# A change to a kernel

A Trainium2 kernel in raw Bass. Each change is traced through the code before it is run; then its result is given, and at the end why.

## The inputs

From the reference program:

~~~python
kernel_name = 'mk_macaron_d2_jaxref_r8_f95d7f'
~~~

The reference program's inputs, by name, type and shape:

~~~text
L0_attn_x: float32 [32, 256, 128]
L0_attn_Wq: float32 [128, 128]
L0_attn_bq: float32 [128]
L0_attn_Wd: float32 [128, 32]
L0_attn_bd: float32 [32]
L0_attn_Wu: float32 [32, 256]
L0_attn_bu: float32 [256]
L0_attn_Wo: float32 [128, 128]
L0_attn_bo: float32 [128]
L0_ffn_weight: float32 [128, 128]
L0_ffn_aux_weight1: float32 [128, 128]
L0_ffn_aux_weight2: float32 [128, 128]
L0_ffn_bias: float32 [128]
L1_attn_Q: float32 [64, 128, 16]
L1_attn_K: float32 [64, 128, 16]
L1_attn_V: float32 [64, 128, 16]
L1_attn_W: float32 [128, 64, 16]
L1_ffn_w_freq_real: float32 [128, 128]
L1_ffn_w_freq_imag: float32 [128, 128]
L1_ffn_bias: float32 [128]
~~~

## The kernel

This version passes the check below. Parts that the changes do not touch are left out, as marked.

~~~python
import concourse.bass as bass
import numpy as np
from concourse import mybir
from contextlib import ExitStack
F32 = mybir.dt.float32
F32R = mybir.dt.float32r
BF16 = mybir.dt.bfloat16
ALU = mybir.AluOpType
ACT = mybir.ActivationFunctionType
AX = mybir.AxisListType
B, T, D = 32, 256, 128
P = 128
TILES = B * T // P
BT = T // P
G = 16
GT = TILES // G
GB = B // G
GW = GT * D
H0, R = 16, 32
E0 = D // H0
H, DQ, DV = 16, 64, 64
PAIRS = H // 2
EPS = 1e-5
Z_EPS = 1e-6
MASKED = -3.0e38
SCORE_SCALE = 1.0 / D
OUT_SCALE = 1.0 / H
LEAD = 5
class Count:
    def __init__(self, i, step=1, base=0):
        self.i, self.step, self.base = i, step, base
    def __add__(self, n):
        return Count(self.i, self.step, self.base + n)
    __radd__ = __add__
    def __sub__(self, n):
        return self + -n
    def __mul__(self, n):
        return Count(self.i, self.step * n, self.base * n)
    __rmul__ = __mul__
def count(n):
    return n.i * n.step + n.base if isinstance(n, Count) else n
def phases(eng, plan, early={}):
    def turn(stages, t):
        for lead, f in stages:
            if 0 <= t + lead < G:
                f(t + lead, (t + lead) % 2)
    last = (G - LEAD) // 2
    before = []
# ... lines 49 to 61 left out
        before = stages
    for t in range(G - LEAD, G):
        turn(before, t)
def batches(eng, batch):
    batch(0, 0, first=True)
    batch(1, 1)
    with eng.bass.Fori(1, B // 2 - 1, engines=[eng.engine], head_slot={eng.engine: 0}) as i:
        for j in range(2):
            batch(Count(i, 2, j), j)
    batch(B - 2, 0)
    batch(B - 1, 1, last=True)
def has_batch(b):
    return isinstance(b, Count) or b < B
def above_0(n):
    return isinstance(n, Count) or n > 0
def build(nc, x, Wq, bq, Wd, bd, Wu, bu, Wo, bo, W1, W2, W3, ffn_bias, Q, K, V, W, w_re, w_im, fft_bias, dft, out):
    ctx = ExitStack()
    with ctx:
        def sb(name, shape, dt=F32):
            return ctx.enter_context(nc.sbuf_tensor(name, shape, dt))
        def sem(name):
            return ctx.enter_context(nc.semaphore(name))
# ... lines 84 to 93 left out
        FFN_B, FFT_B, BO_B, KV_B = 0, D, 2 * D, 3 * D
# ... lines 95 to 114 left out
        pause = sb("pause", [P, 7])
        z_bst = sb("z_bst", [P, BT, 6]); z_mv = sb("z_mv", [P, BT, 2]); z_veps = sb("z_veps", [P, BT])
        z_rstd = sb("z_rstd", [P, BT]); z_xn = sb("z_xn", [P, BT * D]); z_xT = sb("z_xT", [P, T])
        xn = sb("xn", [P, 2, GW])
        xT = sb("xT", [P, 2, GW])
# ... lines 120 to 132 left out
        pT = sb("pT", [P, 2, 2, 3, P])
        vv = space[:, 0:2 * BT * H * DV].rearrange("p (r t n) -> p r t n", r=2, t=BT)
        y_ring = space[:, 2 * BT * H * DV:]
        yT = y_ring.rearrange("p (r a t) -> p r a t", r=2, a=PAIRS)
        ps = ctx.enter_context(nc.psum_tensor("ps", [P, 8, 512], F32))
# ... lines 138 to 151 left out
        s_done = sem("s_done"); max_ready = sem("max_ready"); exp_ready = sem("exp_ready")
        rinv_ready = sem("rinv_ready"); pn_ready = sem("pn_ready"); pt_done = sem("pt_done")
        pTa_ready = sem("pTa_ready"); pTb_ready = sem("pTb_ready")
        pv_done = sem("pv_done"); y_ready = sem("y_ready")
        v_done = sem("v_done"); v_ready = sem("v_ready"); w_done = sem("w_done")
        xhi_ready = sem("xhi_ready"); xlo_ready = sem("xlo_ready")
        z_stats_done = sem("z_stats_done"); z_mv_ready = sem("z_mv_ready"); z_veps_ready = sem("z_veps_ready")
        z_rstd_ready = sem("z_rstd_ready"); z_xn_ready = sem("z_xn_ready"); z_tr_done = sem("z_tr_done")
        z_xT_ready = sem("z_xT_ready"); out_ready = sem("out_ready"); out_done = sem("out_done")
        block = ctx.enter_context(nc.Block())
        FFN_LOADS, SMALL_LOADS, BIAS_LOADS = 3, 9, 4
        X_LOADS = (0, 2, 5, G)
        def xg(g, t=0, n=GT):
            return x_all[:, bass.ds(count(g * GW + t * D), n * D)]
        def xb(b, t=0, n=BT):
            return x_all[:, bass.ds(count(b * (BT * D) + t * D), n * D)]
        LIN_Q, LIN_KV, LIN_C, LIN_N, LIN_O = 1, 2, 4, 5, 7
        kv = ps[:, LIN_KV:LIN_KV + 2, :].rearrange("p b (t n) -> p (b t) n", n=2 * P)
        num_den = ps[:, LIN_N:LIN_N + 2, :].rearrange("p b (t n) -> p (b t) n", n=2 * P)
        BANK_OUT = 5
        def y_turned(g):
            return LIN_O if isinstance(g, int) and g == G - 1 else 0
        V_BANKS, W_BANKS = (4, 7), (0, 6)
        BANK_QK, BANK_S, BANK_X, BANK_T, BANK_Y = 0, 1, 5, 6, 7
        FIRST_V_BANKS = (BANK_X, BANK_T)
        FFN1, LIN, FFN2, SPEC1 = range(4)
        SOFT = 4 * G
        ACT_TILES = {FFN1: 2, LIN: 3, FFN2: 2, SPEC1: 2}
        X_TURN, LN_TURN, W_TURN, V_TURN, Z_TURN = 2, 4, 3, 6, 6
        def pr_of(p):
            return 0 if p % 2 == 0 else 1 + p % PAIRS // 2 % 2
        W_STEPS = ((0, 6), (6, 12), (12, 16))
        QK_SCALES = (SCORE_SCALE, 1.0)
        @block.sync
        def _(sp):
            def tiles_of(a, b0, b1):
                return a[b0:b1].rearrange("b (t p) d -> p (b t) d", p=P)
            for k, w in enumerate((W1, W2, W3)):
                sp.dma_start(w123_s[:, k, :], w).then_inc(in_ffn, 16)
            for loaded, g0, g1 in zip(in_x, X_LOADS, X_LOADS[1:]):
                if g0 == X_LOADS[2]:
                    for dst, src in ((bd_s[:], bd.unsqueeze(1)), (wd_s[:], Wd), (wu_s[:], Wu), (wq_s[:], Wq), (wo_s[:], Wo),
                                     (wre_s[:], w_re), (wim_s[:], w_im), (dft_s[:].rearrange("p a d -> p (a d)"), dft)):
                        sp.dma_start(dst, src).then_inc(in_small, 16)
                sp.dma_start(x_all[:, g0 * GW:g1 * GW].rearrange("p (t d) -> p t d", d=D), tiles_of(x, g0 * GB, g1 * GB)).then_inc(loaded, 16)
            sp.dma_start(q_raw, Q.rearrange("q d h -> q (d h)")).then_inc(in_qk, 16)
            sp.dma_start(k_raw, K.rearrange("q d h -> q (d h)")).then_inc(in_qk, 16)
            sp.dma_start(v_raw, V.rearrange("q d h -> q (d h)")).then_inc(in_vw, 16)
            sp.dma_start(w_raw, W.rearrange("d v h -> d (v h)")).then_inc(in_vw, 16)
            with sp.Fori(0, G) as i:
                g = Count(i)
                sp.wait_ge(out_ready, count(GB * g + GB))
                sp.dma_start(out[bass.ds(count(g * GB), GB)].rearrange("b (t p) d -> p (b t) d", p=P),
                             xg(g).rearrange("p (t d) -> p t d", d=D)).then_inc(out_done, 16)
            sp.wait_ge(out_done, 16 * G)
        @block.gpsimd
        def _(pool):
# ... lines 209 to 215 left out
            nc.gpsimd.memset(vones[:], 1.0)
            pool.wait_ge(pool_step, 3)
            nc.gpsimd.affine_select(out=ident[:], in_=ident[:], compare_op=ALU.not_equal, fill=1.0, base=0,
                                    pattern=[[-1, P]], channel_multiplier=1).then_inc(pool_const, 1)
# ... lines 220 to 222 left out
            nc.gpsimd.affine_select(out=hm, in_=hm, compare_op=ALU.is_ge, fill=0.0, base=0,
                                    pattern=[[0, GB], [-E0, H0], [0, E0]], channel_multiplier=1).then_inc(pool_step, 1)
            pool.wait_ge(pool_step, 4)
            nc.gpsimd.affine_select(out=hm, in_=hm, compare_op=ALU.is_ge, fill=0.0, base=E0 - 1,
                                    pattern=[[0, GB], [E0, H0], [0, E0]], channel_multiplier=-1).then_inc(pool_const, 1)
            POOL0 = 4
            def inv_std(n, j, w):
                pool.wait_ge(mv_ready, count(n + 1))
                if above_0(n - 1):
                    pool.wait_ge(xn_ready, count(n - 1))
                if w == GT and above_0(n - 1):
                    pool.wait_ge(xn_act_ready, count(n - 1))
                if w == GT:
                    nc.gpsimd.tensor_tensor(neg_mean[:, j, :], mv[:, j, :, 0], minus_1[:], ALU.mult).then_inc(neg_mean_ready, 1)
                nc.gpsimd.tensor_tensor(veps[:, j, 0:w], mv[:, j, 0:w, 1], eps_t[:, 0:w], ALU.add).then_inc(pool_step, 1)
                pool.wait_ge(pool_step, count(n + (POOL0 + 1)))
                nc.gpsimd.tensor_tensor(rstd[:, j, 0:w], veps[:, j, 0:w], half_neg[:, 0:w], ALU.pow).then_inc(rstd_ready, 1)
                if w == GT:
                    pool.wait_ge(rstd_ready, count(n + 1))
                    pool.wait_ge(neg_mean_ready, count(n + 1))
                    nc.gpsimd.tensor_tensor(shift[:, j, :], neg_mean[:, j, :], rstd[:, j, :], ALU.mult).then_inc(shift_ready, 1)
            def g_inv_std(phase):
                return lambda g, j: inv_std(g + phase * G, j, GT)
            phases(pool, [[(5, g_inv_std(phase))] for phase in (FFN1, LIN, FFN2, SPEC1)])
            def scale_probs(n, j, buf):
                pool.wait_ge(rinv_ready, count(n + 1))
                r = rinv[:, j, :].rearrange("p (h q) -> p h q", h=2)
                nc.gpsimd.tensor_tensor(pr[:, buf, :, 0, :], pr[:, buf, :, 0, :],
                                        r[:, :, 0:1].to_broadcast([P, 2, P]), ALU.mult)
                nc.gpsimd.tensor_tensor(pr[:, buf, :, 1:3, :].rearrange("p h b k -> p h (b k)"),
                                        pr[:, buf, :, 1:3, :].rearrange("p h b k -> p h (b k)"),
                                        r[:, :, 1:2].to_broadcast([P, 2, 2 * P]), ALU.mult).then_inc(pn_ready, 1)
            pool.wait_ge(in_vw, 32)
            nc.gpsimd.tensor_copy(w_heads.rearrange("d (h v) -> d h v", h=H),
                                  w_raw.rearrange("d (v h) -> d h v", h=H)).then_inc(w_heads_ready, 1)
            def z_inv_std(b):
                pool.wait_ge(z_mv_ready, count(b + 1))
                if above_0(b):
                    pool.wait_ge(z_xn_ready, count(b))
                nc.gpsimd.tensor_tensor(z_veps[:], z_mv[:, :, 1], eps_t[:, 0:BT], ALU.add).then_inc(z_veps_ready, 1)
                pool.wait_ge(z_veps_ready, count(b + 1))
                nc.gpsimd.tensor_tensor(z_rstd[:], z_veps[:], half_neg[:, 0:BT], ALU.pow).then_inc(z_rstd_ready, 1)
            inv_std(SOFT, 0, BT)
            inv_std(SOFT + 1, 1, BT)
            def batch(b, jb, first=False, last=False):
                for p in range(PAIRS):
                    scale_probs(b * PAIRS + p, p % 2, pr_of(p))
                    if p == LN_TURN and has_batch(b + 2):
                        inv_std(b + (SOFT + 2), jb, BT)
                    if p == Z_TURN and not first:
                        z_inv_std(b - 1)
            batches(pool, batch)
            z_inv_std(B - 1)
        @block.vector
        def _(dve):
            nc.vector.memset(bias_bf[:], 0.0)
            nc.vector.memset(kvrow[:], 0.0)
            steps = [0]
            def rowstep(ins):
                steps[0] += 1
                ins.then_inc(su_row, 1)
                dve.wait_ge(su_row, count(steps[0]))
            def split(cur, at, n):
                for part in range(3):
                    piece = bias_bf[32 * part:32 * part + 1, at:at + n]
                    rowstep(nc.vector.tensor_copy(piece, cur))
                    if part < 2:
                        nxt = rest[:, part, 0:n]
                        rowstep(nc.vector.tensor_copy(nxt, piece))
                        rowstep(nc.vector.tensor_tensor(nxt, cur, nxt, ALU.subtract))
                        cur = nxt
            def bias_parts():
                dve.wait_ge(in_bias, 16 * BIAS_LOADS)
                rowstep(nc.vector.tensor_scalar(rows[:, FFT_B:FFT_B + D], rows[:, FFT_B:FFT_B + D], 0.5, None, ALU.mult))
                split(rows[:, 0:3 * D], 0, 3 * D)
                nc.vector.memset(kvrow[:, 0:1], 0.0).then_inc(bias_ready, 1)
            def bias_of_keys_values():
                dve.wait_ge(su_ev, 5)
                nc.vector.tensor_tensor(wkv_lo[:], ps[:, 4, 0:2 * D], wkv_hi[:].bitcast(F32), ALU.subtract)
                nc.vector.tensor_tensor(wq_lo[:], wq_s[:], wq_hi[:].bitcast(F32), ALU.subtract).then_inc(wlin_ready, 1)
                dve.wait_ge(su_pe, 5)
                bu_kv = rows[0:1, KV_B:KV_B + 2 * D].rearrange("p (h s e) -> p s h e", s=2, e=E0)
# ... lines 305 to 322 left out
            def normalise(n, xs, w, j):
                dve.wait_ge(rstd_ready, count(n + 1))
                if above_0(n - 1):
                    dve.wait_ge(tr_done, count(n - 1))
                for t in range(w):
                    last = nc.vector.tensor_scalar(xn[:, j, t * D:(t + 1) * D], xs(t), mv[:, j, t, 0:1],
                                                   rstd[:, j, t:t + 1], ALU.subtract, ALU.mult)
                last.then_inc(xn_ready, 1)
            def g_stats(phase):
                def f(g, j):
                    if phase == FFN1 and isinstance(g, int) and g in X_LOADS:
                        dve.wait_ge(in_x[X_LOADS.index(g)], 16)
                    stats(g + phase * G, lambda t: xg(g, t, 1), GT, j, 0 if phase == FFN1 else g + ((phase - 1) * G + 1))
                return f
            def g_norm(phase):
                return lambda g, j: normalise(g + phase * G, lambda t: xg(g, t, 1), GT - ACT_TILES[phase], j)
            def add_tanh(k):
                def f(g, j):
                    dve.wait_ge(th_ready, count(g + (k * G + 1)))
                    nc.vector.scalar_tensor_tensor(out=xg(g), in0=th[:, j, :], scalar=0.5, in1=xg(g),
                                                   op0=ALU.mult, op1=ALU.add).then_inc(x_ready, 1)
                return f
            def add_bank(done, base, bank):
                def f(g, j):
                    dve.wait_ge(done, count(g + (base + 1)))
                    nc.vector.tensor_tensor(xg(g), ps[:, bank(j), :], xg(g), ALU.add).then_inc(x_ready, 1)
                return f
            def phi_k(g, j):
                dve.wait_ge(v0_ready, count(g + 1))
                if above_0(g):
                    dve.wait_ge(ctx_done, count(g))
                nc.vector.scalar_tensor_tensor(out=phk[:], in0=ek[:], scalar=1.0, in1=kv[:, :, 0:P],
                                               op0=ALU.min, op1=ALU.max).then_inc(phk_ready, 1)
            def phi_q(g, j):
                dve.wait_ge(eq_ready, count(g + 1))
                if above_0(g - 1):
                    dve.wait_ge(nd_done, count(g - 1))
                nc.vector.scalar_tensor_tensor(out=phq[:, j, :], in0=eq[:], scalar=1.0, in1=rq[:],
                                               op0=ALU.min, op1=ALU.add).then_inc(phq_ready, 1)
            def x_lin_low(g, j):
                dve.wait_ge(xT_ready, count(g + (G + 1)))
                if isinstance(g, Count) or g >= 2:
                    dve.wait_ge(q_done, count(g - 1))
                    dve.wait_ge(kv_done, count(g - 1))
                nc.vector.tensor_tensor(xl_lo[:, j, :], ps[:, 0, :], xl_hi[:, j, :].bitcast(F32), ALU.subtract).then_inc(xllo_ready, 1)
            def context_mask(g, j):
                dve.wait_ge(ctx_done, count(g + 1))
                if above_0(g):
                    dve.wait_ge(nd_done, count(g))
                c = ps[:, LIN_C, :].rearrange("p (b n) -> p b n", b=GB)
                nc.vector.tensor_tensor(cbd[:, :, 0:P], c[:, :, 0:P], head_mask[:], ALU.mult)
                nc.vector.tensor_tensor(cbd[:, :, P:], head_mask[:].rearrange("p b (h e) -> p b h e", e=E0)[:, :, :, 0],
                                        c[:, :, P:P + 1].to_broadcast([P, GB, H0]), ALU.mult).then_inc(cbd_ready, 1)
            def z_and_y(g, j):
                dve.wait_ge(nd_done, count(g + 1))
                nc.vector.tensor_scalar(den[:], num_den[:, :, P:P + H0], Z_EPS, None, ALU.add).then_inc(den_ready, 1)
                dve.wait_ge(den_ready, count(g + 1))
                nc.vector.reciprocal(zr[:], den[:]).then_inc(zr_ready, 1)
                dve.wait_ge(zr_ready, count(g + 1))
                if above_0(g):
                    dve.wait_ge(y0t_done, count(g))
                nc.vector.tensor_tensor(y0[:].rearrange("p t (h e) -> p t h e", e=E0),
                                        num_den[:, :, 0:P].rearrange("p t (h e) -> p t h e", e=E0),
                                        zr[:].unsqueeze(3).to_broadcast([P, GT, H0, E0]), ALU.mult).then_inc(y0_ready, 1)
            phases(dve, [[(3, g_norm(FFN1)), (5, g_stats(FFN1)), (0, add_tanh(0))],
                         [(1, context_mask), (1, phi_q), (4, g_norm(LIN)), (5, g_stats(LIN)), (3, x_lin_low), (2, phi_k), (1, z_and_y),
                          (0, add_bank(mm_done, G, lambda j: LIN_O))],
                         [(3, g_norm(FFN2)), (5, g_stats(FFN2)), (0, add_tanh(1))],
                         [(3, g_norm(SPEC1)), (5, g_stats(SPEC1)), (0, add_bank(mm_done, 3 * G, lambda j: BANK_OUT + j))]],
                   early={-2: bias_parts, 1: bias_of_keys_values})
            def ln_soft_stats(b, j):
                stats(b + SOFT, lambda t: xb(b, t, 1), BT, j, 4 * G)
            def ln_soft_norm(b, j):
                normalise(b + SOFT, lambda t: xb(b, t, 1), BT, j)
            def x_low(b, j):
                dve.wait_ge(xhi_ready, count(b + 1))
                nc.vector.tensor_tensor(x_lo[:, j, :], ps[:, BANK_X, 0:T], x_hi[:, j, :].bitcast(F32), ALU.subtract).then_inc(xlo_ready, 1)
            def qk_low(n, j):
                dve.wait_ge(qkhi_ready, count(n + 1))
                if above_0(2 * n - 2):
                    dve.wait_ge(s_done, count(2 * n - 2))
                nc.vector.tensor_tensor(qk_lo[:, j], qk_raw[:, P:] if j == 0 else ps[:, BANK_QK, P:],
                                        qk_hi[:, j].bitcast(F32), ALU.subtract).then_inc(qklo_ready, 1)
            def mask_scores(n, j):
                if above_0(2 * n - 2):
                    dve.wait_ge(exp_ready, count(2 * n - 2))
                for h in range(2):
                    dve.wait_ge(s_done, count(2 * n + (1 + h)))
                    nc.vector.memset(pause[:, 2 * j + h:2 * j + h + 1], 0.0)
                    for qt in range(2):
                        w = (qt + 1) * P
                        o = ps[:, BANK_S + 2 * j + h, qt * P:qt * P + w]
                        last = nc.vector.tensor_tensor_reduce(o, o, mask[:, T - w:T], -1.0, -MASKED, ALU.add, ALU.min,
                                                              neg_max[:, j, 2 * h + qt:2 * h + qt + 1])
                    last.then_inc(max_ready, 1)
            def inv_sum(n, j):
                dve.wait_ge(exp_ready, count(2 * n + 2))
                if above_0(n - 1):
                    dve.wait_ge(pn_ready, count(n - 1))
                nc.vector.reciprocal(rinv[:, j, :], rsum[:, j, :]).then_inc(rinv_ready, 1)
            def probs_T(n, j):
                dve.wait_ge(pt_done, count(n + 1))
                if above_0(n - 1):
                    dve.wait_ge(pv_done, count(n - 1))
                nc.vector.tensor_copy(pT[:, j].rearrange("p h b q -> p (h b q)")[:, 0:512],
                                      ps[:, BANK_T, :]).then_inc(pTa_ready, 1)
            def add_z(b, w_after=None):
                dve.wait_ge(w_done, count(b + 1 if w_after is None else w_after))
                nc.vector.tensor_tensor(xb(b), ps[:, BANK_X, 0:BT * D], xb(b), ALU.add).then_inc(x_ready, 1)
            def add_spectral(b, w_after):
                dve.wait_ge(w_done, count(w_after))
                nc.vector.tensor_tensor(xb(b), ps[:, BANK_X, BT * D:], xb(b), ALU.add).then_inc(out_ready, 1)
            def z_stats(b):
                dve.wait_ge(x_ready, count(b + (SOFT + 1)))
                nc.vector.memset(pause[:, 6:7], 0.0)
                for t in range(BT):
                    last = nc.vector.bn_stats(z_bst[:, t, :], xb(b, t, 1))
                last.then_inc(z_stats_done, 1)
                dve.wait_ge(z_stats_done, count(b + 1))
                nc.vector.memset(pause[:, 5:6], 0.0)
                for t in range(BT):
                    last = nc.vector.bn_aggr(z_mv[:, t, :], z_bst[:, t, :])
                last.then_inc(z_mv_ready, 1)
            def z_norm(b):
                dve.wait_ge(z_rstd_ready, count(b + 1))
                if above_0(b):
                    dve.wait_ge(z_tr_done, count(b))
                for t in range(BT):
                    last = nc.vector.tensor_scalar(z_xn[:, t * D:(t + 1) * D], xb(b, t, 1), z_mv[:, t, 0:1],
                                                   z_rstd[:, t:t + 1], ALU.subtract, ALU.mult)
                last.then_inc(z_xn_ready, 1)
            def qk_weights_low():
                for i in range(4):
                    dve.wait_ge(su_hi, count(i + 1))
                    at = slice(512 * (i % 2), 512 * (i % 2) + 512)
                    nc.vector.scalar_tensor_tensor(out=wqk_lo[:, i // 2, at], in0=ps[:, i, :], scalar=QK_SCALES[i // 2],
                                                   in1=wqk_hi[:, i // 2, at].bitcast(F32),
                                                   op0=ALU.mult, op1=ALU.subtract).then_inc(su_lo, 1)
            def v_low():
                for i in range(2):
                    dve.wait_ge(su_hi, count(4 + i + 1))
                    nc.vector.tensor_tensor(v_lo[:, 512 * i:512 * i + 512], ps[:, V_BANKS[i], :],
                                            v_hi[:, 512 * i:512 * i + 512].bitcast(F32), ALU.subtract).then_inc(su_lo, 1)
            ln_soft_stats(0, 0)
            ln_soft_norm(0, 0)
            ln_soft_stats(1, 1)
            qk_weights_low()
            x_low(0, 0)
            v_low()
            ln_soft_norm(1, 1)
            qk_low(0, 0)
            qk_low(1, 1)
            mask_scores(0, 0)
            mask_scores(1, 1)
            def batch(b, jb, first=False, last=False):
                for p in range(0, PAIRS, 2):
                    n = b * PAIRS + p
                    inv_sum(n, 0)
                    if p == 0 and above_0(b - 1):
                        z_norm(b - 2)
                    if p == LN_TURN and has_batch(b + 2):
                        ln_soft_stats(b + 2, jb)
                    if p == Z_TURN and not first:
                        z_stats(b - 1)
                    if p == X_TURN and not last:
                        x_low(b + 1, 1 - jb)
                    if not (first and p == 0):
                        probs_T(n - 1, 1)
                    if not (last and p == PAIRS - 2):
                        qk_low(n + 2, 0)
                    if p + 1 == LN_TURN + 3 and has_batch(b + 2):
                        ln_soft_norm(b + 2, jb)
                    if not (last and p == PAIRS - 2):
                        qk_low(n + 3, 1)
                    if p + 1 == W_TURN + 2 and not first:
                        add_z(b - 1)
                        if above_0(b - 1):
                            add_spectral(b - 2, b)
                    probs_T(n, 0)
                    inv_sum(n + 1, 1)
                    if not (last and p == PAIRS - 2):
                        mask_scores(n + 2, 0)
                        mask_scores(n + 3, 1)
            batches(dve, batch)
            z_norm(B - 2)
            probs_T(B * PAIRS - 1, 1)
            add_spectral(B - 2, B)
            add_z(B - 1, B + 1)
            z_stats(B - 1)
            z_norm(B - 1)
            add_spectral(B - 1, B + 2)
        @block.scalar
        def _(act):
            for done, dst, src in ((in_bias, rows[:, FFN_B:FFN_B + D], ffn_bias.unsqueeze(0)), (in_small, bq_col[:], bq.unsqueeze(1)),
                                   (in_bias, rows[:, FFT_B:FFT_B + D], fft_bias.unsqueeze(0)),
                                   (in_bias, rows[:, BO_B:BO_B + D], bo.unsqueeze(0)), (in_bias, rows[:, KV_B:KV_B + 2 * D], bu.unsqueeze(0))):
                act.dma_start(dst, src).then_inc(done, 16)
            act.wait_ge(su_pe, 1)
            nc.scalar.copy(wt_s[:, 0:2, :].rearrange("p a d -> p (a d)"), ps[:, 0, 0:2 * D]).then_inc(su_ev, 1)
            act.wait_ge(su_pe, 2)
            nc.scalar.copy(w23[:], ps[:, 2, 0:D]).then_inc(su_ev, 1)
            act.wait_ge(su_pe, 3)
            nc.scalar.copy(wc[:], ps[:, 3, 0:D]).then_inc(su_ev, 1)
            def small_out():
                act.wait_ge(su_pe, 4)
                nc.scalar.copy(wt_s[0:R, 2, :], ps[0:R, 2, 0:D])
                nc.scalar.copy(abT[:, 0, :], ps[:, 3, 0:D])
                nc.scalar.mul(abT[:, 1, :], ps[:, 3, D:2 * D], -1.0).then_inc(su_ev, 1)
                act.wait_ge(su_pe, 5)
                nc.scalar.copy(wkv_hi[:], ps[:, 4, 0:2 * D])
                nc.scalar.copy(wq_hi[:], wq_s[:])
                nc.scalar.mul(circ[:], ps[:, 2, D:2 * D], 0.5 / D).then_inc(su_ev, 1)
            def qk_weights_high():
                for i in range(4):
                    act.wait_ge(su_pe, count(6 + i))
                    nc.scalar.mul(wqk_hi[:, i // 2, 512 * (i % 2):512 * (i % 2) + 512], ps[:, i, :], QK_SCALES[i // 2]).then_inc(su_hi, 1)
            def v_high():
                for i in range(2):
                    act.wait_ge(su_pe, count(10 + i))
                    nc.scalar.copy(v_hi[:, 512 * i:512 * i + 512], ps[:, V_BANKS[i], :]).then_inc(su_hi, 1)
            def w_out():
                for i in range(2):
                    act.wait_ge(su_pe, count(12 + i))
                    nc.scalar.mul(wz[:, 4 * i:4 * i + 4, :].rearrange("p h d -> p (h d)"), ps[:, W_BANKS[i], :], OUT_SCALE).then_inc(su_ev, 1)
            def act_norm(phase):
# ... lines 548 to 572 left out
            def tanh(phase, k):
                def f(g, j):
                    act.wait_ge(mm_done, count(g + (phase * G + 1)))
                    if above_0(g + (phase * G - 1)):
                        act.wait_ge(x_ready, count(g + (phase * G - 1)))
                    nc.scalar.activation(th[:, j, :], ps[:, BANK_OUT + j, :], ACT.Tanh).then_inc(th_ready, 1)
                return f
            def exp_k(g, j):
                act.wait_ge(kv_done, count(g + 1))
                if above_0(g):
                    act.wait_ge(phk_ready, count(g))
                nc.scalar.activation(ek[:], kv[:, :, 0:P], ACT.Exp, bias=-1.0).then_inc(ek_ready, 1)
            def values_lin(g, j):
                if above_0(g):
                    act.wait_ge(ctx_done, count(g))
                nc.scalar.copy(vones[:, :, 0:P], kv[:, :, P:2 * P]).then_inc(v0_ready, 1)
            def exp_q(g, j):
                act.wait_ge(q_done, count(g + 1))
                if above_0(g):
                    act.wait_ge(phq_ready, count(g))
                nc.scalar.activation(eq[:], ps[:, LIN_Q, :], ACT.Exp, bias=bq_col[:])
                nc.scalar.activation(rq[:], ps[:, LIN_Q, :], ACT.Relu, bias=bq_col[:]).then_inc(eq_ready, 1)
            def y0T_out(g, j):
                act.wait_ge(y0t_done, count(g + 1))
                act.wait_ge(mm_done, count(g + G))
                nc.scalar.copy(yT0[:], ps[:, y_turned(g), :]).then_inc(yT0_ready, 1)
            phases(act, [[(2, xT_out(FFN1)), (3, act_norm(FFN1)), (1, tanh(FFN1, 0))],
# ... lines 600 to 602 left out
                   early={0: small_out})
            def x_high(b, j):
                act.wait_ge(tr_done, count(b + (SOFT + 1)))
                if above_0(2 * PAIRS * (b - 1)):
                    act.wait_ge(s_done, count(2 * PAIRS * (b - 1)))
                nc.scalar.copy(x_hi[:, j, :], ps[:, BANK_X, 0:T]).then_inc(xhi_ready, 1)
            def qk_whole(n):
                act.wait_ge(qk_done, count(n + 1))
                if above_0(n - 1):
                    act.wait_ge(qklo_ready, count(n - 1))
                    act.wait_ge(s_done, count(2 * n - 2))
                nc.scalar.copy(qk_raw[:], ps[:, BANK_QK, :]).then_inc(qk_out, 1)
            def qk_high_even(n, evens):
                act.wait_ge(qk_out, count(evens))
                if above_0(2 * n - 2):
                    act.wait_ge(s_done, count(2 * n - 2))
                nc.scalar.copy(qk_hi[:, 0], qk_raw[:, P:]).then_inc(qkhi_ready, 1)
            def qk_high_odd(n):
                act.wait_ge(qk_done, count(n + 1))
                if above_0(2 * n - 2):
                    act.wait_ge(s_done, count(2 * n - 2))
                nc.scalar.copy(qk_odd[:], ps[:, BANK_QK, :].rearrange("p (s k) -> p s k", s=2)[:, :, 0:P])
                nc.scalar.copy(qk_hi[:, 1], ps[:, BANK_QK, P:]).then_inc(qkhi_ready, 1)
            def exp_head(n, j, h, buf):
                act.wait_ge(max_ready, count(2 * n + (1 + h)))
                if h == 0:
                    kept = n - 1 if buf == 0 else n - 3
                    if above_0(kept):
                        act.wait_ge(pt_done, count(kept))
                    if above_0(n - 1):
                        act.wait_ge(rinv_ready, count(n - 1))
                for qt in range(2):
                    w = (qt + 1) * P
                    at = 2 * h + qt
                    dst = pr[:, buf, h, 0, :] if qt == 0 else pr[:, buf, h, 1:3, :].rearrange("p b k -> p (b k)")
                    last = nc.scalar.activation(dst, ps[:, BANK_S + 2 * j + h, qt * P:qt * P + w], ACT.Exp,
                                                bias=neg_max[:, j, at:at + 1], scale=-1.0, accum_out=rsum[:, j, at:at + 1])
                last.then_inc(exp_ready, 1)
            def probs_T(n, j):
                act.wait_ge(pt_done, count(n + 1))
                if above_0(n - 1):
                    act.wait_ge(pv_done, count(n - 1))
                nc.scalar.copy(pT[:, j].rearrange("p h b q -> p (h b q)")[:, 512:768], ps[:, BANK_Y, j * T:(j + 1) * T]).then_inc(pTb_ready, 1)
            def values_out(b, j, c, bank=BANK_X):
                act.wait_ge(v_done, count(4 * b + (c + 1)))
                if c == 0:
                    if above_0(PAIRS * (b - 1)):
                        act.wait_ge(pv_done, count(PAIRS * (b - 1)))
                nc.scalar.copy(vv[:, j, c % 2, 512 * (c // 2):512 * (c // 2) + 512], ps[:, bank, :]).then_inc(v_ready, 1)
            def y_out(b, jb, p, first=False):
                act.wait_ge(pv_done, count(b * PAIRS + p))
                if p == 1 and above_0(b - 1):
                    act.wait_ge(w_done, count(b - 1))
                at = jb * PAIRS + p - 1
                if at > 0:
                    nc.scalar.copy(y_ring[:, (at - 1) * T:(at + 1) * T], ps[:, BANK_Y, :]).then_inc(y_ready, 1)
                else:
                    if not first:
                        nc.scalar.copy(yT[:, 1, PAIRS - 1, :], ps[:, BANK_Y, 0:T])
                    nc.scalar.copy(yT[:, 0, 0, :], ps[:, BANK_Y, T:2 * T]).then_inc(y_ready, 1)
            def last_y_out():
                act.wait_ge(pv_done, B * PAIRS)
                nc.scalar.copy(yT[:, 1, PAIRS - 1, :], ps[:, BANK_Y, 0:T]).then_inc(y_ready, 1)
            def z_xT_out(b, w_after=None):
                act.wait_ge(z_tr_done, count(b + 1))
                if above_0(b):
                    act.wait_ge(w_done, count(b + 1 if w_after is None else w_after))
                nc.scalar.copy(z_xT[:], ps[:, BANK_X, T:2 * T]).then_inc(z_xT_ready, 1)
            qk_weights_high()
            x_high(0, 0)
            v_high()
            w_out()
            qk_whole(0)
            qk_high_even(0, 1)
            for c in range(2):
                values_out(0, 0, c, FIRST_V_BANKS[c])
            qk_high_odd(1)
            exp_head(0, 0, 0, 0)
            exp_head(0, 0, 1, 0)
            def batch(b, jb, first=False, last=False):
                for p in range(0, PAIRS, 2):
                    n = b * PAIRS + p
                    if p > 0:
                        y_out(b, jb, p - 1, first)
                    elif not first:
                        y_out(b - 1, 1 - jb, PAIRS - 1)
                    if not (last and p == PAIRS - 2):
                        qk_whole(n + 2)
                    if p == 0:
                        values_out(b, jb, 2)
                    if p == X_TURN and above_0(b - 1):
                        z_xT_out(b - 2)
                    if p == X_TURN and not last:
                        x_high(b + 1, 1 - jb)
                    if p == V_TURN and not last:
                        values_out(b + 1, 1 - jb, 0)
                    if not (last and p == PAIRS - 2):
                        qk_high_even(n + 2, b * (PAIRS // 2) + (p // 2 + 2))
                    exp_head(n + 1, 1, 0, pr_of(p + 1))
                    if not (first and p == 0):
                        probs_T(n - 1, 1)
                    if not (last and p == PAIRS - 2):
                        qk_high_odd(n + 3)
                    exp_head(n + 1, 1, 1, pr_of(p + 1))
                    if p == 0:
                        values_out(b, jb, 3)
                    if p == V_TURN and not last:
                        values_out(b + 1, 1 - jb, 1)
                    probs_T(n, 0)
                    if not (last and p == PAIRS - 2):
                        exp_head(n + 2, 0, 0, 0)
                        exp_head(n + 2, 0, 1, 0)
            batches(act, batch)
            y_out(B - 1, 1, PAIRS - 1)
            z_xT_out(B - 2)
            probs_T(B * PAIRS - 1, 1)
            last_y_out()
            z_xT_out(B - 1, B + 1)
        @block.tensor
        def _(pe):
            mm, tr = nc.tensor.matmul, nc.tensor.transpose
            wu_kv = wu_s[:].rearrange("r (h s e) -> r s h e", s=2, e=E0)
            pe.wait_ge(pool_const, 3)
            pe.wait_ge(in_ffn, 16 * FFN_LOADS)
            tr(ps[:, 0, 0:D], w123_s[:, 0, :], ident[:])
            tr(ps[:, 0, D:2 * D], w123_s[:, 1, :], ident[:]).then_inc(su_pe, 1)
            pe.wait_ge(su_ev, 1)
            mm(ps[:, 2, 0:D], wt_s[:, 1, :], w123_s[:, 2, :], start=True, stop=True).then_inc(su_pe, 1)
            pe.wait_ge(su_ev, 2)
            mm(ps[:, 3, 0:D], wt_s[:, 0, :], w23[:], start=True, stop=True).then_inc(su_pe, 1)
            pe.wait_ge(su_ev, 3)
# ... lines 734 to 748 left out
            def qk_weights():
                pe.wait_ge(in_qk, 32)
                for i in range(4):
                    raw = (q_raw, k_raw)[i // 2].rearrange("q (d h) -> q h d", h=H)
                    for h in range(H // 2):
                        last = tr(ps[:, i, h * DQ:(h + 1) * DQ], raw[:, (i % 2) * (H // 2) + h, :], ident[0:DQ, 0:DQ])
                    last.then_inc(su_pe, 1)
            def v_weights():
                pe.wait_ge(in_vw, 32)
                v_h = v_raw.rearrange("v (d h) -> v h d", h=H)
                for h in range(H):
                    last = tr(ps[:, V_BANKS[h // 8], (h % 8) * DV:(h % 8 + 1) * DV], v_h[:, h, :], ident[0:DV, 0:DV])
                    if h % 8 == 7:
                        last.then_inc(su_pe, 1)
            def out_weights():
                pe.wait_ge(w_heads_ready, 1)
                pe.wait_ge(su_lo, 1)
                for p in range(PAIRS):
                    last = tr(ps[:, W_BANKS[p // 4], (p % 4) * D:(p % 4 + 1) * D], w_heads[:, p * P:(p + 1) * P], ident[:])
                    if p % 4 == 3:
                        last.then_inc(su_pe, 1)
# ... lines 770 to 792 left out
            def bias_rows(at, n):
                return bias_bf[:, at:at + n].unsqueeze(1).to_broadcast([P, 512 // n, n])
# ... lines 795 to 830 left out
            def queries(g, j):
                if above_0(g):
                    pe.wait_ge(eq_ready, count(g))
                o = ps[:, LIN_Q, :]
                mm(o, wq_hi[:], xl_hi[:, j, :], start=True, stop=False, skip_group_check=True)
                mm(o, wq_hi[:], xl_lo[:, j, :], start=False, stop=False, skip_group_check=True)
                mm(o, wq_lo[:], xl_hi[:, j, :], start=False, stop=True, skip_group_check=True).then_inc(q_done, 1)
# ... lines 838 to 875 left out
            phases(pe, [[(2, transpose(FFN1)), (1, product(FFN1, wc[:], FFN_B, th_ready, 0))],
# ... lines 877 to 880 left out
                   early={0: small_products})
            def x_transpose(b, j):
                pe.wait_ge(xn_ready, count(b + (SOFT + 1)))
                for t in range(BT):
                    last = tr(ps[:, BANK_X, t * P:(t + 1) * P], xn[:, j, t * D:(t + 1) * D], ident[:])
                last.then_inc(tr_done, 1)
            def qk_product(n, p, jb, j):
# ... lines 888 to 909 left out
            def probs_transpose(n, j, buf, y_calls):
                pe.wait_ge(pn_ready, count(n + 1))
                if above_0(n):
                    pe.wait_ge(pTa_ready, count(n))
                for k in range(6):
                    if k == 4 and above_0(n):
                        pe.wait_ge(pTb_ready, count(n))
                        pe.wait_ge(y_ready, count(y_calls))
                    to = ps[:, BANK_T, k * P:(k + 1) * P] if k < 4 else ps[:, BANK_Y, j * T + (k - 4) * P:j * T + (k - 3) * P]
                    last = tr(to, pr[:, buf, k // 3, k % 3, :], ident[:])
                last.then_inc(pt_done, 1)
            def values(b, j, c, bank=BANK_X):
                at = slice(512 * (c // 2), 512 * (c // 2) + 512)
                tok = slice((c % 2) * P, (c % 2 + 1) * P)
                mm(ps[:, bank, :], x_hi[:, j, tok], v_hi[:, at], start=True, stop=False, skip_group_check=True)
                mm(ps[:, bank, :], x_hi[:, j, tok], v_lo[:, at], start=False, stop=False, skip_group_check=True)
                mm(ps[:, bank, :], x_lo[:, j, tok], v_hi[:, at], start=False, stop=True, skip_group_check=True).then_inc(v_done, 1)
            def products(n, p, jb, j, half):
                pe.wait_ge(pTa_ready, count(n + 1))
                pe.wait_ge(pTb_ready, count(n + 1))
                for kt in range(BT):
                    for k in range(2):
                        h = 2 * p + k
                        last = mm(ps[k * DV:(k + 1) * DV, BANK_Y, half * T + kt * P:(half + 1) * T], vv[:, jb, kt, h * DV:(h + 1) * DV],
                                  pT[:, j, k, 0:2, :] if kt == 0 else pT[:, j, k, 2, :], start=(kt == 0), stop=(kt == 1),
                                  skip_group_check=True)
                last.then_inc(pv_done, 1)
            def project_out(b, j, steps, only=False):
                pe.wait_ge(y_ready, count(PAIRS // 2 * (b + 1) + 1))
                for k in range(*steps):
                    t, p = k // PAIRS, k % PAIRS
                    last = mm(ps[:, BANK_X, t * D:(t + 1) * D], yT[:, j, p, t * P:(t + 1) * P], wz[:, p, :],
                              start=(p == 0), stop=(p == PAIRS - 1), skip_group_check=True)
                if (only or not above_0(b)) and steps[1] == BT * PAIRS:
                    last.then_inc(w_done, 1)
            def spectral_transpose(b):
                pe.wait_ge(z_xn_ready, count(b + 1))
                for t in range(BT):
                    last = tr(ps[:, BANK_X, T + t * P:T + (t + 1) * P], z_xn[:, t * D:(t + 1) * D], ident[:])
                last.then_inc(z_tr_done, 1)
            def spectral_product(b):
                o = ps[:, BANK_X, BT * D:]
                mm(o.rearrange("p (t d) -> p t d", d=D), ones_bf[:, 0:P],
                   bias_bf[:, FFT_B:FFT_B + D].unsqueeze(1).to_broadcast([P, BT, D]), start=True, stop=False, skip_group_check=True)
                for t in range(BT):
                    last = mm(o[:, t * D:(t + 1) * D], z_xT[:, t * P:(t + 1) * P], circ[:], start=False, stop=True,
                              skip_group_check=True)
                last.then_inc(w_done, 1)
            qk_weights()
            pe.wait_ge(x_ready, 4 * G)
            x_transpose(0, 0)
            v_weights()
            out_weights()
            pe.wait_ge(su_lo, 4)
            pe.wait_ge(xlo_ready, 1)
            pe.wait_ge(su_ev, 6)
            qk_product(0, 0, 0, 0)
            pe.wait_ge(su_lo, 6)
            values(0, 0, 0)
            pe.wait_ge(su_ev, 7)
            values(0, 0, 1, FIRST_V_BANKS[1])
            pe.wait_ge(qk_out, 1)
            qk_product(1, 1, 0, 1)
            scores(0, 0, 0)
            scores(1, 0, 1)
            def batch(b, jb, first=False, last=False):
                for p in range(PAIRS):
                    n, j = b * PAIRS + p, p % 2
                    if not (last and p >= PAIRS - 2):
                        if p % 2 == 0:
                            pe.wait_ge(qklo_ready, count(n + 2))
                        else:
                            pe.wait_ge(qk_out, count(b * (PAIRS // 2) + (p // 2 + 2)))
                        qk_product(n + 2, (p + 2) % PAIRS, jb if p + 2 < PAIRS else 1 - jb, j)
                    if p < 2:
                        pe.wait_ge(v_ready, count(4 * b + (p + 2)))
                        values(b, jb, p + 2)
                    if p == X_TURN:
                        pe.wait_ge(v_ready, count(4 * (b + 1)))
                        if not last:
                            x_transpose(b + 1, 1 - jb)
                        if above_0(b - 1):
                            spectral_transpose(b - 2)
                    if p == W_TURN and not first:
                        if not last:
                            pe.wait_ge(xlo_ready, count(b + 2))
                        if above_0(b - 1):
                            pe.wait_ge(z_xT_ready, count(b - 1))
                    if W_TURN <= p < W_TURN + len(W_STEPS) and not first:
                        project_out(b - 1, 1 - jb, W_STEPS[p - W_TURN])
                    if p == W_TURN + len(W_STEPS) - 1 and above_0(b - 1):
                        spectral_product(b - 2)
                    if p == V_TURN and not last:
                        pe.wait_ge(xlo_ready, count(b + 2))
                        if not first:
                            pe.wait_ge(x_ready, count(b + SOFT))
                        if above_0(b - 1):
                            pe.wait_ge(out_ready, count(b - 1))
                    if p > V_TURN and not last:
                        pe.wait_ge(v_ready, count(4 * (b + 1) + (p - V_TURN)))
                    if p >= V_TURN and not last:
                        values(b + 1, 1 - jb, p - V_TURN)
                    if not (first and p == 0):
                        probs_transpose(n - 1, 1 - j, pr_of(p - 1), b * (PAIRS // 2) + p // 2)
                    if p % 2 == 1:
                        if not (last and p == PAIRS - 1):
                            scores(n + 1, jb if p + 1 < PAIRS else 1 - jb, 0)
                            scores(n + 2, jb if p + 2 < PAIRS else 1 - jb, 1)
                        pe.wait_ge(pTb_ready, count(n))
                        if p > 1:
                            products(n - 2, p - 2, jb, 1, 0)
                        elif not first:
                            products(n - 2, PAIRS - 1, 1 - jb, 1, 0)
                        products(n - 1, p - 1, jb, 0, 1)
            batches(pe, batch)
            pe.wait_ge(out_ready, B - 2)
            spectral_transpose(B - 2)
            probs_transpose(B * PAIRS - 1, 1, pr_of(PAIRS - 1), B * PAIRS // 2)
            pe.wait_ge(z_xT_ready, B - 1)
            spectral_product(B - 2)
            products(B * PAIRS - 1, PAIRS - 1, 1, 1, 0)
            pe.wait_ge(out_ready, B - 1)
            project_out(B - 1, 1, (0, BT * PAIRS), only=True)
            spectral_transpose(B - 1)
            pe.wait_ge(z_xT_ready, B)
            spectral_product(B - 1)
_INS = ["L0_attn_x", "L0_attn_Wq", "L0_attn_bq", "L0_attn_Wd", "L0_attn_bd", "L0_attn_Wu", "L0_attn_bu",
        "L0_attn_Wo", "L0_attn_bo", "L0_ffn_weight", "L0_ffn_aux_weight1", "L0_ffn_aux_weight2", "L0_ffn_bias",
        "L1_attn_Q", "L1_attn_K", "L1_attn_V", "L1_attn_W", "L1_ffn_w_freq_real", "L1_ffn_w_freq_imag", "L1_ffn_bias"]
def dft_tables():
    a = 2 * np.pi / D * (np.arange(D)[:, None] * np.arange(D)[None, :] % D)
    return np.concatenate([np.cos(a), np.sin(a), -np.sin(a)], axis=1).astype(np.float32)
def kernel(**inputs):
# ... lines 1043 to 1046 left out
    for name in _INS:
        a = np.ascontiguousarray(inputs[name])
        arrays[name] = a
        args.append(nc.dram_tensor(name, a.shape, mybir.dt.from_np(a.dtype), kind="ExternalInput").ap())
    arrays["dft"] = dft_tables()
    args.append(nc.dram_tensor("dft", (D, 3 * D), F32, kind="ExternalInput").ap())
    args.append(nc.dram_tensor("out", (B, T, D), F32, kind="ExternalOutput").ap())
# ... lines 1054 to 1057 left out
~~~

## The check

Each version is built for the chip and then run in the instruction-level simulator with its race detector on. The run must end, and the outputs must be finite and agree with the reference within bounds. A version can fail by a data race, a semaphore race, a deadlock, NaN or inf, wrong values, a read of memory that it has not written, or a refusal by the build. The simulator fills memory that was never written with NaN and refuses most reads of bytes that still belong to an earlier tile.

## Change 1, to the kernel above

~~~diff
--- before.py
+++ after.py
@@ -258,7 +258,7 @@
             def z_inv_std(b):
                 pool.wait_ge(z_mv_ready, count(b + 1))
                 if above_0(b):
-                    pool.wait_ge(z_xn_ready, count(b))
+                    pool.wait_ge(z_xn_ready, count(BT * b))
                 nc.gpsimd.tensor_tensor(z_veps[:], z_mv[:, :, 1], eps_t[:, 0:BT], ALU.add).then_inc(z_veps_ready, 1)
                 pool.wait_ge(z_veps_ready, count(b + 1))
                 nc.gpsimd.tensor_tensor(z_rstd[:], z_veps[:], half_neg[:, 0:BT], ALU.pow).then_inc(z_rstd_ready, 1)
@@ -396,6 +396,8 @@
                 normalise(b + SOFT, lambda t: xb(b, t, 1), BT, j)
             def x_low(b, j):
                 dve.wait_ge(xhi_ready, count(b + 1))
+                if above_0(b - 2):
+                    dve.wait_ge(z_xT_ready, count(b - 2))
                 nc.vector.tensor_tensor(x_lo[:, j, :], ps[:, BANK_X, 0:T], x_hi[:, j, :].bitcast(F32), ALU.subtract).then_inc(xlo_ready, 1)
             def qk_low(n, j):
                 dve.wait_ge(qkhi_ready, count(n + 1))
@@ -426,6 +428,12 @@
                     dve.wait_ge(pv_done, count(n - 1))
                 nc.vector.tensor_copy(pT[:, j].rearrange("p h b q -> p (h b q)")[:, 0:512],
                                       ps[:, BANK_T, :]).then_inc(pTa_ready, 1)
+            def values_copy(b, j, c):
+                dve.wait_ge(v_done, count(4 * b + (c + 1)))
+                if c == 0:
+                    if above_0(PAIRS * (b - 1)):
+                        dve.wait_ge(pv_done, count(PAIRS * (b - 1)))
+                nc.vector.tensor_copy(vv[:, j, c % 2, 512 * (c // 2):512 * (c // 2) + 512], ps[:, BANK_X, :]).then_inc(v_ready, 1)
             def add_z(b, w_after=None):
                 dve.wait_ge(w_done, count(b + 1 if w_after is None else w_after))
                 nc.vector.tensor_tensor(xb(b), ps[:, BANK_X, 0:BT * D], xb(b), ALU.add).then_inc(x_ready, 1)
@@ -443,14 +451,13 @@
                 for t in range(BT):
                     last = nc.vector.bn_aggr(z_mv[:, t, :], z_bst[:, t, :])
                 last.then_inc(z_mv_ready, 1)
-            def z_norm(b):
-                dve.wait_ge(z_rstd_ready, count(b + 1))
-                if above_0(b):
-                    dve.wait_ge(z_tr_done, count(b))
-                for t in range(BT):
-                    last = nc.vector.tensor_scalar(z_xn[:, t * D:(t + 1) * D], xb(b, t, 1), z_mv[:, t, 0:1],
-                                                   z_rstd[:, t:t + 1], ALU.subtract, ALU.mult)
-                last.then_inc(z_xn_ready, 1)
+            def z_norm(b, t):
+                if t == 0:
+                    dve.wait_ge(z_rstd_ready, count(b + 1))
+                    if above_0(b):
+                        dve.wait_ge(z_tr_done, count(b))
+                nc.vector.tensor_scalar(z_xn[:, t * D:(t + 1) * D], xb(b, t, 1), z_mv[:, t, 0:1],
+                                        z_rstd[:, t:t + 1], ALU.subtract, ALU.mult).then_inc(z_xn_ready, 1)
             def qk_weights_low():
                 for i in range(4):
                     dve.wait_ge(su_hi, count(i + 1))
@@ -479,17 +486,23 @@
                     n = b * PAIRS + p
                     inv_sum(n, 0)
                     if p == 0 and above_0(b - 1):
-                        z_norm(b - 2)
+                        z_norm(b - 2, 0)
                     if p == LN_TURN and has_batch(b + 2):
                         ln_soft_stats(b + 2, jb)
                     if p == Z_TURN and not first:
                         z_stats(b - 1)
                     if p == X_TURN and not last:
                         x_low(b + 1, 1 - jb)
+                    if p == 0:
+                        values_copy(b, jb, 2)
+                    if p == V_TURN and not last:
+                        values_copy(b + 1, 1 - jb, 0)
                     if not (first and p == 0):
                         probs_T(n - 1, 1)
                     if not (last and p == PAIRS - 2):
                         qk_low(n + 2, 0)
+                    if p == 0 and above_0(b - 1):
+                        z_norm(b - 2, 1)
                     if p + 1 == LN_TURN + 3 and has_batch(b + 2):
                         ln_soft_norm(b + 2, jb)
                     if not (last and p == PAIRS - 2):
@@ -504,12 +517,14 @@
                         mask_scores(n + 2, 0)
                         mask_scores(n + 3, 1)
             batches(dve, batch)
-            z_norm(B - 2)
+            z_norm(B - 2, 0)
+            z_norm(B - 2, 1)
             probs_T(B * PAIRS - 1, 1)
             add_spectral(B - 2, B)
             add_z(B - 1, B + 1)
             z_stats(B - 1)
-            z_norm(B - 1)
+            z_norm(B - 1, 0)
+            z_norm(B - 1, 1)
             add_spectral(B - 1, B + 2)
         @block.scalar
         def _(act):
@@ -686,16 +701,12 @@
                         y_out(b, jb, p - 1, first)
                     elif not first:
                         y_out(b - 1, 1 - jb, PAIRS - 1)
+                    if p == X_TURN and not last:
+                        x_high(b + 1, 1 - jb)
                     if not (last and p == PAIRS - 2):
                         qk_whole(n + 2)
-                    if p == 0:
-                        values_out(b, jb, 2)
                     if p == X_TURN and above_0(b - 1):
                         z_xT_out(b - 2)
-                    if p == X_TURN and not last:
-                        x_high(b + 1, 1 - jb)
-                    if p == V_TURN and not last:
-                        values_out(b + 1, 1 - jb, 0)
                     if not (last and p == PAIRS - 2):
                         qk_high_even(n + 2, b * (PAIRS // 2) + (p // 2 + 2))
                     exp_head(n + 1, 1, 0, pr_of(p + 1))
@@ -943,7 +954,7 @@
                 if (only or not above_0(b)) and steps[1] == BT * PAIRS:
                     last.then_inc(w_done, 1)
             def spectral_transpose(b):
-                pe.wait_ge(z_xn_ready, count(b + 1))
+                pe.wait_ge(z_xn_ready, count(BT * b + BT))
                 for t in range(BT):
                     last = tr(ps[:, BANK_X, T + t * P:T + (t + 1) * P], z_xn[:, t * D:(t + 1) * D], ident[:])
                 last.then_inc(z_tr_done, 1)
@@ -975,6 +986,12 @@
             def batch(b, jb, first=False, last=False):
                 for p in range(PAIRS):
                     n, j = b * PAIRS + p, p % 2
+                    if p == X_TURN:
+                        pe.wait_ge(v_ready, count(4 * (b + 1)))
+                        if above_0(b - 1):
+                            spectral_transpose(b - 2)
+                        if not last:
+                            x_transpose(b + 1, 1 - jb)
                     if not (last and p >= PAIRS - 2):
                         if p % 2 == 0:
                             pe.wait_ge(qklo_ready, count(n + 2))
@@ -984,12 +1001,6 @@
                     if p < 2:
                         pe.wait_ge(v_ready, count(4 * b + (p + 2)))
                         values(b, jb, p + 2)
-                    if p == X_TURN:
-                        pe.wait_ge(v_ready, count(4 * (b + 1)))
-                        if not last:
-                            x_transpose(b + 1, 1 - jb)
-                        if above_0(b - 1):
-                            spectral_transpose(b - 2)
                     if p == W_TURN and not first:
                         if not last:
                             pe.wait_ge(xlo_ready, count(b + 2))
~~~

### Trace

1. The diff, in order.
- Pool `z_inv_std`: the wait on `z_xn_ready` goes from b to 2b (`BT` = 2).
- DVE `x_low(b)`: new wait `z_xT_ready >= b-2` when `above_0(b - 2)`.
- DVE: new `values_copy(b, j, c)`, which waits `v_done` (and `pv_done` at c == 0), reads `ps[:, BANK_X, :]` (bank 5), writes `vv` and increments `v_ready`.
- DVE `z_norm(b, t)`: one tile per call, one `z_xn_ready` increment per call.
- DVE `batch`: `values_copy` for c=2 at p=0 and c=0 at p=6; the second `z_norm` half goes after `qk_low(n + 2, 0)`. The tail calls both halves.
- ACT `batch`: `values_out` for c=2 and c=0 removed; `x_high` now precedes `qk_whole` and `z_xT_out`.
- PE `spectral_transpose`: waits `z_xn_ready >= 2b+2`.
- PE `batch` at p=2: the transposes move ahead of `qk_product`, the spectral one first.

2. `z_xn_ready` counts. `z_norm(k, 0)` and `z_norm(k, 1)` bring it to 2k+2. `spectral_transpose(0)` waits 2, `spectral_transpose(30)` waits 62, `spectral_transpose(31)` waits 64; the final value is 2·32 = 64. Pool `z_inv_std(b)` waits 2b, which means both halves of `z_norm(b-1)`, before it overwrites `z_rstd`. `BT * b` on a `Count` goes through `__rmul__`, scaling step and base alike. No other printed wait uses this semaphore.

3. Does the second half of `z_norm` lose a guard? Its waits on `z_rstd_ready` and `z_tr_done` sit in the t == 0 call, earlier on the same queue. Between the halves come a copy from bank 5, `probs_T` and `qk_low`; none writes `z_mv`, `z_rstd` or `xb(b-2)`. `z_stats(b-1)`, which rewrites `z_mv`, comes at p=6, and `add_spectral(b-2)` at p=4. The increment is attached to each producing instruction.

4. `v_ready` now has two incrementing engines. Can a wait be met by the wrong one? At the start ACT does c=0 and c=1: value 2. PE at p=0 runs `pe.wait_ge(v_ready, count(4 * b + (p + 2)))`, 2 for b=0, then `values(0,0,2)` makes `v_done` 3. DVE `values_copy` waits 3 and makes `v_ready` 3. PE at p=1 waits 3, issues c=3, `v_done` 4; ACT makes 4. PE at p=2 waits 4. At p=6 PE issues `values(1,1,0)`, `v_done` 5, DVE makes 5; at p=7 PE waits 4+1=5, issues c=1, `v_done` 6, ACT makes 6. Batch 1 p=0 waits 6. A middle trip, b=10: 42, 43, 44, then 45, and batch 11 starts at 46. Batch 31 ends at 128, PE's p=2 wait. After the two at the start, both on ACT, each copy waits for a product that waited for the previous copy, so the increments form one chain.

5. `vv` hazards. DVE c=0 for batch b waits `pv_done >= 8(b-1)`, so the slot's readers in batch b-2 are done. ACT c=1 has no such wait, but its `v_done` comes from a product issued after `v_ready >= 4b+1`, hence after DVE c=0. c=2 and c=3 follow the chain. Readers: `products` at p=1 uses heads 0 and 1, from c=0 and c=1, covered by the waits at p=0 and p=1. Heads 8 to 15 are read from pair 4 on, after the p=2 wait for `4 * (b + 1)`. The declaration of `space` is left out; `pT`, its partner operand, is fp32 and already written by a DVE `tensor_copy`. The VectorE input is PSUM and the output SBUF, both permitted. Whatever `space` held earlier, DVE's first `vv` write follows `v_done >= 3`, behind PE's weight transposes and ACT's first copies.

6. Bank 5 around the copies. The Trainium skill's PSUM page says two engines on one bank and quadrant at once collide, even two reads. The next PE write after each copy waits on `v_ready`, and ACT's following copy waits on that write. Before `values(b+1, .., 0)` PE waits `xlo_ready`, `x_ready` and `out_ready`, so earlier DVE and ACT reads are finished.

7. Bank 5 at p=2. PE writes T:2T (spectral), then 0:T (`x_transpose`, increment on `tr_done`). ACT `x_high` waits `tr_done`, so neither write is open. `z_xT_out` comes after `x_high` on ACT's queue, so `x_transpose` cannot still be writing. In the last batch there is no `x_transpose` and `z_tr_done` alone suffices.
Could DVE `x_low` read while ACT runs `z_xT_out`? In batch b the call is `x_low(b+1)`, waiting `z_xT_ready >= b-1`. Batch 2 waits 1, given by `z_xT_out(0)`; batch 30 waits 29, given by `z_xT_out(28)`. Batches 0 and 1 have no `z_xT_out`, and `above_0(-1)` and `above_0(0)` are false. `xhi_ready` keeps `x_high` apart. The new wait supplies exactly the order the ACT reordering requires. `project_out` then waits for `xlo_ready >= b+2` and `z_xT_ready >= b-1`.

8. Deadlock at PE p=2, with n = 8b. PE now needs `v_ready` 4b+4 and `z_xn_ready` 2b-2 before `qk_product(8b+4)`.
- ACT `values_out(b, jb, 3)` lies in its p=0 turn after `qk_high_odd(n+3)`, which needs `qk_done` 8b+4, from PE p=1, and after `exp_head(n+1)`, whose maxima come from the previous DVE turn.
- DVE `z_norm(b-2, 1)` lies after `values_copy(b,2)`, `probs_T(n-1)` and `qk_low(n+2)`, fed by PE p=0 and ACT's p=0 `qk_whole`/`qk_high_even`. Pool's `z_rstd` came from p=6 of batch b-1.
Neither needs anything from PE p=2. `scores` and `qk_product` are partly left out, but their position relative to each other is unchanged.

9. The new wait in `x_low`: ACT reaches `z_xT_out(b-2)` after `x_high` (PE p=2 transpose) and `qk_whole(8b+4)`. That needs `qk_done` 8b+5 (PE p=2), `qklo_ready` 8b+3 and `s_done` 16b+6 (PE p=1). PE's product waits `qklo_ready` 8b+4, from `qk_low(8b+3)` in DVE's p=0 turn. `w_done` b-1 dates from batch b-1. No arrow returns to DVE's p=2 turn. `y_out(.., 1)` before `x_high` wants `pv_done` 8b+1, from PE p=1.

10. `values_copy` on DVE. At p=0 it wants `v_done` 4b+3, issued in PE p=0 before `probs_transpose(n-1)`, so it may precede `probs_T(n-1)`. At p=6 it follows `z_stats(b-1)`; PE's `values(b+1,..,0)` needs `x_ready` and `out_ready` from DVE's p=4 turn. PE p=7 waits for that copy after its `qk_out` wait, supplied by ACT's p=6 `qk_whole`. Neither turn closes a cycle.

11. `x_high` earlier on ACT: it overwrites `x_hi[:, 1-jb]`, last read by batch b-1's `qk_product`, issued before that batch's last scores; `s_done >= 16b` stays inside the function. The last-batch guards `not last` moved with their calls.

12. Tail: `z_norm(30, 0/1)` gives 62, PE transposes, ACT copies, `add_z(31)`, `z_stats(31)`, Pool waits 62, `z_norm(31, 0/1)` gives 64, and the last spectral product follows.

13. Forecast: no fault found. The riskiest accesses are DVE's reads of bank 5 beside ACT's; they are closed by `dve.wait_ge(z_xT_ready, count(b - 2))` and the alternating `v_done`/`v_ready` chain. The arithmetic is unchanged, so the values should hold. Remaining risk lies in the omitted lines.

Verdict before the run: it passes the check (chance of passing: 90 in 100).

### Result

The version passed the check. It also gave the right result on a Trainium2 chip.

## Why change 1 passed

A near version failed with a data race:

~~~text
PsumBankConflict: PSUM bank conflict (core 0): Activation READ(ps) and the earlier PE WRITE(ps) both use PSUM bank 5, partitions 0-31, and nothing orders them: the earlier instruction is PE instruction #1623 and engine Activation is only synchronized with PE instructions through #1621.
Prior Instruction I-7157 :  PE Matmult out=[dt.float32@ps_set+2944:[[4096, 128], [1, 128]]] in=[dt.float32@ident_set:[[128, 128], [1, 128]], dt.float32@z_xn_set+128:[[256, 128], [1, 128]]] start_tensor_calc=True stop_tensor_calc=True is_transpose=True tile_size=(128, 128) tile_position=(0, 0)  update:S[z_tr_done]++1
[cut]
~~~

From that version to this one:

~~~diff
--- before.py
+++ after.py
@@ -989,8 +989,8 @@
                     if p == X_TURN:
                         pe.wait_ge(v_ready, count(4 * (b + 1)))
+                        if above_0(b - 1):
+                            spectral_transpose(b - 2)
                         if not last:
                             x_transpose(b + 1, 1 - jb)
-                        if above_0(b - 1):
-                            spectral_transpose(b - 2)
                     if not (last and p >= PAIRS - 2):
                         if p % 2 == 0:
~~~

The tightest place is PSUM bank 5 at `p == X_TURN`. PE writes it twice there: `spectral_transpose(b - 2)` into columns T:2T and `x_transpose(b + 1, 1 - jb)` into 0:T. ACT now runs `x_high` first, and for these two writes it waits only on `tr_done`, which `x_transpose` increments; its other wait, on `s_done`, concerns neither of them. With the spectral transpose issued first, that count also covers it, since PE matmuls complete in program order according to the skill's TensorE page.

The near version issued `x_transpose` first. `tr_done` then released ACT's read of `ps[:, BANK_X, 0:T]` while the spectral transposes were still unordered with it. The message shows this: ACT READ against PE instruction #1623, an `is_transpose` matmul reading `z_xn_set` and updating `z_tr_done`, with ACT synchronized only through #1621. The `x_high` copy as the reader is likely; the message does not name it. Columns differ, but the message's rule, and the skill's PSUM page, go by bank and partitions.

On the other side, ACT's `z_xT_out` follows `x_high` on its queue, and DVE's `x_low` read of the same bank is held off by `dve.wait_ge(z_xT_ready, count(b - 2))`: `x_low(3)` waits for 1.

The trace in hindsight. The forecast was right. Step 7 decided it: spectral transpose first, `tr_done` last, so "neither write is open", exactly the order the near version lacked. Its counts hold: batch 2 waits 1, batch 30 waits 29. Steps 2 and 4 also recount correctly: 64 final `z_xn_ready`, 128 final `v_ready`.

Step 13 is incomplete rather than wrong: it names the DVE reads as riskiest and leaves out the PE order that the near run shows to be decisive.

Steps 8 and 9 rested partly on the left-out `scores` and `qk_product`, step 5 on the left-out `space`. The pass settles the deadlock doubts of steps 8 to 10 in the simulator, and the separate chip run gave the right result.

To carry over. When a consumer that waits on one of two PE writes to a PSUM bank is moved ahead of the other consumer, check that the semaphore it waits on belongs to the last PE write issued into that bank, even where the columns differ.
